# A change to a kernel

A Trainium2 kernel in raw Bass. Each change is traced through the code before it is run; then its result is given, and at the end why.

## The inputs

From the reference program:

~~~python
kernel_name = 'mk_macaron_d1_jaxref_r4_484ca6'
~~~

The reference program's inputs, by name, type and shape:

~~~text
L0_attn_x: float32 [32, 512, 256]
L0_attn_Wq: float32 [256, 256]
L0_attn_Wk: float32 [256, 256]
L0_attn_Wv: float32 [256, 256]
L0_attn_Wf: float32 [256, 256]
L0_attn_g_norm_w: float32 [64]
L0_attn_Wo: float32 [256, 256]
L0_ffn_m1: float32 [256, 64]
L0_ffn_m2: float32 [64, 16, 64]
L0_ffn_mb: float32 [16, 64]
L0_ffn_w1: float32 [256, 16, 64]
L0_ffn_w2: float32 [64, 16, 256]
L0_ffn_b2: float32 [256]
~~~

## The kernel

This version passes the check below. Parts that the changes do not touch are left out, as marked.

~~~python
from contextlib import ExitStack
import concourse.bass as bass
from concourse import mybir
P = 128
class Tile:
    def __init__(self, n0, base, tiles, i=None, unroll=2):
        self.n = n0 if i is None else i * unroll + n0
        self.row = self.n - base
        self.slot = n0 % 2
        self.half = n0 // 2 if i is None else i * (unroll // 2) + n0 // 2
        self.ring = n0 % 4
        self.chunk = (n0 - base) % 4
        self.seq = (n0 - base) // 4 if i is None else i * (unroll // 4) + (n0 - base) // 4
        self.last = base + tiles
    def has(self, lag):
        return not isinstance(self.n, int) or 0 <= self.n - lag < self.last
def after(eng, sem, tile, lag=0):
    if tile.has(lag):
        eng.wait_ge(sem, tile.n + (1 - lag))
def after_dma(eng, sems, tile, lag=0):
    if tile.has(lag):
        eng.wait_ge(sems[tile.slot], tile.half * 16 + 16 * (1 - lag // 2))
def after_ring_dma(eng, sems, tile, lag=0):
    if tile.has(lag):
        eng.wait_ge(sems[tile.ring], tile.seq * 16 + 16 * (1 - lag // 4))
def pipeline(eng, stages, tiles, base, unroll, longest_lag):
    stages = [(*entry, 0)[:3] for entry in stages]
    low = min(o for _, o, _ in stages)
    high = max(o for _, o, _ in stages)
    def step(s, i=None):
        for stage, offset, extra in stages:
            if i is not None or 0 <= s + offset < tiles + extra:
                stage(Tile(base + s + offset, base, tiles, i, unroll))
    start = -(-(longest_lag - low) // unroll) * unroll
    trips = max((tiles - high - start) // unroll, 0)
    for s in range(-high, start):
        step(s)
    if trips:
        with eng.Fori(0, trips) as i:
            for s in range(unroll):
                step(start + s, i)
    for s in range(start + trips * unroll, tiles - low):
        step(s)
def build(nc, a, out, tiles, d_model, d_ff, d2, d_low, heads):
    f32, f16, bf16 = mybir.dt.float32, mybir.dt.float16, mybir.dt.bfloat16
    ALU = mybir.AluOpType
    ACT = mybir.ActivationFunctionType
    AX = mybir.AxisListType
    KD = d_model // P
    KF = d_ff // P
    GROUPS = d_ff // d2
    BANK = 512
    EPS = 1e-5
    S_LOW = 64.0
    S_UP = 64.0
    S_DOWN = 16.0
    FFN_SCALE = 0.5 / (S_UP * S_DOWN)
    FLOOR = -3.0e38
    FAR_BELOW = -(2.0 ** 40)
    S_ATT = 64.0
    HD = d_model // heads
    PAIRS = d_model // P
    CHUNKS = 4
    GATE = 1.0 / 8.0
    QK_SCALE = float(HD) ** -0.5
    MIDDLE = P // 2
    ctx = ExitStack()
    with ctx:
        def sb(name, shape, dt=f32):
            return ctx.enter_context(nc.sbuf_tensor(name, shape, dt))
        def sem(name):
            return ctx.enter_context(nc.semaphore(name))
        def pair(name):
            return [sem(f"{name}0"), sem(f"{name}1")]
        def four(name):
            return [sem(f"{name}{r}") for r in range(4)]
        def psum(scope, name, cols, dt=f32):
            return scope.enter_context(nc.psum_tensor(name, [P, cols], dt))
        ident16 = sb("ident16", [P, P], f16)
        far_ident = sb("far_ident", [P, P], bf16)
        w1_hl = sb("w1_hl", [P, 2, KD, d_ff], f16)
        w2_hl = sb("w2_hl", [P, 2, KF, d_model], f16)
        m1_hl = sb("m1_hl", [P, 2, KD, P], f16)
        m2_high2 = sb("m2_high2", [P, d_ff], f16)
        m2_low_mb = sb("m2_low_mb", [P, d_ff], f16)
        half_b2 = sb("half_b2", [P, d_model])
        restart = sb("restart", [P, d_ff])
        minus_half = sb("minus_half", [P, 1])
        eps_col = sb("eps_col", [P, 1])
        eps_sum_col = sb("eps_sum_col", [P, 1])
        ident32 = sb("ident32", [P, P])
# ... lines 92 to 103 left out
        var_eps = sb("var_eps", [P, 2, 1])
        rstd = sb("rstd", [P, 2, 1])
        xc = sb("xc", [P, 2, d_model])
        xn_hl = sb("xn_hl", [P, 2, 2, d_model], f16)
        xT_hl = sb("xT_hl", [P, 4, 2, KD, P], f16)
        step = sb("step", [P, GROUPS, d2 + 2], bf16)
        low_h1 = sb("low_h1", [P, 2, P], f16)
        names = ["w1", "w2", "m1", "m2", "mb"]
        loaded = {n: sem(f"loaded_{n}") for n in names + ["b2", "wqkfv", "wo", "g"]}
        mb_rows_placed = sem("mb_rows_placed")
        ident_zeroed, ident_made = sem("ident_zeroed"), sem("ident_made")
        far_zeroed = sem("far_zeroed")
        consts_set = sem("consts_set")
        highs_made, lows_made = sem("highs_made"), sem("lows_made")
        mb_chain = sem("mb_chain")
        masks_zeroed, masks_made, wo_scaled = sem("masks_zeroed"), sem("masks_made"), sem("wo_scaled")
        with ExitStack() as staging:
            def st(name, shape, dt=f32):
                return staging.enter_context(nc.sbuf_tensor(name, shape, dt))
            w1_f = st("w1_f", [P, KD, d_ff])
            w2_f = st("w2_f", [P, KF, d_model])
            m1_f = st("m1_f", [P, KD, P])
            m2_f = st("m2_f", [P, d_ff])
            mb_f = st("mb_f", [1, d_ff])
            mb_rest = st("mb_rest", [1, 2, d_ff])
            mb_parts = st("mb_parts", [1, 3, d_ff], f16)
            b2_f = st("b2_f", [P, d_model])
            wqkfv_f = st("wqkfv_f", [P, KD, 4, d_model])
            wo_f = st("wo_f", [P, KD, d_model])
            g_f = st("g_f", [P, 1])
            tri_f = st("tri_f", [P, P])
            half_f = st("half_f", [P, P])
            with nc.Block() as block:
                @block.sync
                def _(sp):
                    sp.dma_start(m1_f[:, :, 0:d_low],
                                 a["m1"].rearrange("(k p) l -> p k l", p=P)).then_inc(loaded["m1"], 16)
                    sp.dma_start(m1_f[:, :, d_low:P],
                                 a["m1"].rearrange("(k p) l -> p k l", p=P)).then_inc(loaded["m1"], 16)
                    for h in range(2):
                        sp.dma_start(m2_f[h * d_low:(h + 1) * d_low, :],
                                     a["m2"].rearrange("l x y -> l (x y)")).then_inc(loaded["m2"], 16)
                    sp.dma_start(mb_f[:, :], a["mb"].rearrange("(a x) y -> a (x y)", a=1)).then_inc(loaded["mb"], 16)
                    sp.dma_start(w1_f[:, :, :],
                                 a["w1"].rearrange("(k p) x y -> p k (x y)", p=P)).then_inc(loaded["w1"], 16)
                    for h in range(2):
                        sp.dma_start(w2_f[h * d2:(h + 1) * d2, :, :],
                                     a["w2"].rearrange("y (c h) d -> h y c d", h=2)[h]).then_inc(loaded["w2"], 16)
                    sp.dma_start(b2_f[:, :], a["b2"].rearrange("(a d) -> a d", a=1).broadcast_to([P, d_model])
                                 ).then_inc(loaded["b2"], 16)
                    for n, w in enumerate(("Wq", "Wk", "Wv", "Wf")):
                        sp.dma_start(wqkfv_f[:, :, n], a[w].rearrange("(k p) d -> p k d", p=P)
                                     ).then_inc(loaded["wqkfv"], 16)
                    sp.dma_start(wo_f[:, :, :], a["Wo"].rearrange("(k p) d -> p k d", p=P)).then_inc(loaded["wo"], 16)
                    for h in range(P // HD):
                        sp.dma_start(g_f[h * HD:(h + 1) * HD, :], a["g"].rearrange("(v a) -> v a", a=1)
                                     ).then_inc(loaded["g"], 16)
                    sp.wait_ge(mb_chain, 5)
                    sp.wait_ge(consts_set, 1)
                    sp.dma_start(m2_low_mb[d_low:d_low + 3, :], mb_parts[0:1, :, :]).then_inc(mb_rows_placed, 16)
                    sp.wait_ge(mb_rows_placed, 16)
                @block.gpsimd
                def _(pool):
                    nc.gpsimd.memset(ident16[:, :], 0.0).then_inc(ident_zeroed, 1)
                    pool.wait_ge(ident_zeroed, 1)
                    nc.gpsimd.affine_select(out=ident16[:, :], in_=ident16[:, :], compare_op=ALU.not_equal,
                                            fill=1.0, base=0, pattern=[[-1, P]],
                                            channel_multiplier=1).then_inc(ident_made, 1)
                    nc.gpsimd.memset(far_ident[:, :], 0.0).then_inc(far_zeroed, 1)
                    pool.wait_ge(far_zeroed, 1)
                    nc.gpsimd.affine_select(out=far_ident[:, :], in_=far_ident[:, :], compare_op=ALU.not_equal,
                                            fill=FAR_BELOW, base=0, pattern=[[-1, P]],
                                            channel_multiplier=1).then_inc(ident_made, 1)
                    nc.gpsimd.memset(minus_half[:, :], -0.5)
                    nc.gpsimd.memset(eps_col[:, :], EPS)
                    nc.gpsimd.memset(eps_sum_col[:, :], EPS * HD)
                    nc.gpsimd.memset(restart[:, :], 0.0).then_inc(ident_zeroed, 1)
                    pool.wait_ge(ident_zeroed, 2)
                    nc.gpsimd.memset(restart[:, 0:d_ff:d2], FLOOR).then_inc(ident_made, 1)
                    nc.gpsimd.memset(ident32[:, :], 0.0).then_inc(masks_zeroed, 1)
                    pool.wait_ge(masks_zeroed, 1)
                    nc.gpsimd.affine_select(out=ident32[:, :], in_=ident32[:, :], compare_op=ALU.not_equal,
                                            fill=1.0, base=0, pattern=[[-1, P]],
                                            channel_multiplier=1).then_inc(masks_made, 1)
                    nc.gpsimd.memset(causal[:, :], 1.0).then_inc(masks_zeroed, 1)
                    pool.wait_ge(masks_zeroed, 2)
                    nc.gpsimd.affine_select(out=causal[:, :], in_=causal[:, :], compare_op=ALU.is_ge,
                                            fill=0.0, base=0, pattern=[[1, P]],
                                            channel_multiplier=-1).then_inc(masks_made, 1)
                    nc.gpsimd.memset(half_f[:, :], 1.0).then_inc(masks_zeroed, 1)
                    pool.wait_ge(masks_zeroed, 3)
                    nc.gpsimd.affine_select(out=half_f[:, :], in_=half_f[:, :], compare_op=ALU.is_ge,
                                            fill=0.0, base=MIDDLE - 1, pattern=[[0, P]],
                                            channel_multiplier=-1).then_inc(masks_made, 1)
                    pool.wait_ge(masks_made, 3)
                    nc.gpsimd.tensor_scalar(early16[:, :], half_f[:, :], GATE, None, ALU.mult)
                    nc.gpsimd.tensor_scalar(late16[:, :], half_f[:, :], -GATE, GATE, ALU.mult, ALU.add)
                    nc.gpsimd.tensor_tensor(tri_f[:, :], causal[:, :], half_f[:, :],
                                            ALU.subtract).then_inc(masks_made, 1)
                    pool.wait_ge(masks_made, 4)
                    nc.gpsimd.tensor_scalar(ramp16[:, :], tri_f[:, :], GATE, None, ALU.mult)
                    nc.gpsimd.memset(own_head[:, :], 0.0).then_inc(masks_zeroed, 1)
                    pool.wait_ge(masks_zeroed, 4)
                    for h in range(P // HD):
                        nc.gpsimd.memset(own_head[h * HD:(h + 1) * HD, h * HD:(h + 1) * HD], 1.0
                                         ).then_inc(masks_made, 1)
                @block.scalar
                def _(act):
                    nc.scalar.preload_act_table_set("natural_log_exp_and_others")
                    act.wait_ge(loaded["m1"], 32)
                    nc.scalar.activation(m1_hl[:, 0], m1_f[:, :, :], ACT.Copy, scale=S_LOW).then_inc(highs_made, 1)
                    act.wait_ge(loaded["m2"], 32)
                    nc.scalar.activation(m2_high2[:, :], m2_f[:, :], ACT.Copy, scale=S_LOW).then_inc(highs_made, 1)
                    act.wait_ge(loaded["w1"], 16)
                    nc.scalar.activation(w1_hl[:, 0], w1_f[:, :, :], ACT.Copy, scale=S_UP).then_inc(highs_made, 1)
                    act.wait_ge(loaded["w2"], 32)
                    nc.scalar.activation(w2_hl[:, 0], w2_f[:, :, :], ACT.Copy, scale=S_DOWN).then_inc(highs_made, 1)
                    act.wait_ge(loaded["b2"], 16)
                    nc.scalar.activation(half_b2[:, :], b2_f[:, :], ACT.Copy, scale=0.5).then_inc(highs_made, 1)
                    act.wait_ge(loaded["wqkfv"], 64)
                    nc.scalar.activation(wqkfv_hl[:, 0], wqkfv_f[:, :, :, :].rearrange("p k n d -> p k (n d)"),
                                         ACT.Copy, scale=S_ATT).then_inc(highs_made, 1)
                    act.wait_ge(wo_scaled, 1)
                    nc.scalar.activation(wo_hl[:, 0], wo_f[:, :, :], ACT.Copy, scale=S_ATT).then_inc(highs_made, 1)
                @block.vector
                def _(dve):
                    nc.vector.memset(step[:, :, :], 0.0)
                    nc.vector.memset(m2_low_mb[d_low:P, :], 0.0).then_inc(consts_set, 1)
                    nc.vector.memset(low_h1[d_low:P, :, :], S_LOW)
                    dve.wait_ge(loaded["mb"], 16)
                    nc.vector.tensor_scalar(mb_parts[:, 0], mb_f[:, :], S_LOW, None, ALU.mult).then_inc(mb_chain, 1)
                    dve.wait_ge(mb_chain, 1)
                    nc.vector.scalar_tensor_tensor(mb_rest[:, 0], mb_f[:, :], S_LOW, mb_parts[:, 0],
                                                   ALU.mult, ALU.subtract).then_inc(mb_chain, 1)
                    dve.wait_ge(mb_chain, 2)
                    nc.vector.tensor_copy(mb_parts[:, 1], mb_rest[:, 0]).then_inc(mb_chain, 1)
                    dve.wait_ge(mb_chain, 3)
                    nc.vector.tensor_sub(mb_rest[:, 1], mb_rest[:, 0], mb_parts[:, 1]).then_inc(mb_chain, 1)
                    dve.wait_ge(mb_chain, 4)
                    nc.vector.tensor_copy(mb_parts[:, 2], mb_rest[:, 1]).then_inc(mb_chain, 1)
                    dve.wait_ge(highs_made, 1)
                    nc.vector.scalar_tensor_tensor(m1_hl[:, 1], m1_f[:, :, :], S_LOW, m1_hl[:, 0],
                                                   ALU.mult, ALU.subtract)
                    dve.wait_ge(highs_made, 2)
                    nc.vector.scalar_tensor_tensor(m2_low_mb[0:d_low, :], m2_f[0:d_low, :], S_LOW,
                                                   m2_high2[0:d_low, :], ALU.mult, ALU.subtract)
                    dve.wait_ge(highs_made, 3)
                    nc.vector.scalar_tensor_tensor(w1_hl[:, 1], w1_f[:, :, :], S_UP, w1_hl[:, 0],
                                                   ALU.mult, ALU.subtract)
                    dve.wait_ge(highs_made, 4)
                    nc.vector.scalar_tensor_tensor(w2_hl[:, 1], w2_f[:, :, :], S_DOWN, w2_hl[:, 0],
                                                   ALU.mult, ALU.subtract)
                    dve.wait_ge(highs_made, 6)
                    nc.vector.scalar_tensor_tensor(wqkfv_hl[:, 1],
                                                   wqkfv_f[:, :, :, :].rearrange("p k n d -> p k (n d)"), S_ATT,
                                                   wqkfv_hl[:, 0], ALU.mult, ALU.subtract)
                    dve.wait_ge(loaded["wo"], 16)
                    dve.wait_ge(loaded["g"], 32)
                    nc.vector.tensor_scalar(wo_f[:, :, :], wo_f[:, :, :], g_f[:, :], None,
                                            ALU.mult).then_inc(wo_scaled, 1)
                    dve.wait_ge(highs_made, 7)
                    nc.vector.scalar_tensor_tensor(wo_hl[:, 1], wo_f[:, :, :], S_ATT, wo_hl[:, 0],
                                                   ALU.mult, ALU.subtract)
        class Norm:
# ... lines 268 to 274 left out
            def load(self, sp, t, src_t):
                after(sp, self.centred, t, lag=2)
                sp.dma_start(x_in[:, t.slot], src_t[t.row]).then_inc(self.loaded[t.slot], 16)
            def stats(self, dve, t):
                after(dve, self.centred, t, lag=2)
                after(dve, self.var_eps_made, t, lag=2)
                after_dma(dve, self.loaded, t)
                nc.vector.bn_stats(stats[:, t.slot], x_in[:, t.slot]).then_inc(self.stats_made, 1)
            def aggregate(self, dve, t):
                if isinstance(t.n, int):
                    after(dve, self.stats_made, t)
                nc.vector.bn_aggr(moments[:, t.slot], stats[:, t.slot]).then_inc(self.moments_made, 1)
            def centre(self, pool, t):
# ... lines 288 to 294 left out
                nc.gpsimd.tensor_tensor(xc[:, t.slot], x_in[:, t.slot],
                                        moments[:, t.slot, 0:1].broadcast_to([P, d_model]), ALU.subtract).then_inc(self.centred, 1)
            def high(self, act, t):
                after(act, self.rstd_made, t)
                after(act, self.centred, t)
                after(act, self.xT_done, t, lag=2)
                nc.scalar.activation(xn_hl[:, t.slot, 0], xc[:, t.slot], ACT.Copy,
                                     scale=rstd[:, t.slot]).then_inc(self.high_made, 1)
            def low(self, dve, t):
                after(dve, self.high_made, t)
                nc.vector.scalar_tensor_tensor(xn_hl[:, t.slot, 1], xc[:, t.slot], rstd[:, t.slot],
                                               xn_hl[:, t.slot, 0], ALU.mult,
                                               ALU.subtract).then_inc(self.low_made, 1)
            def transpose(self, pe, t, xT_ps):
                after(pe, self.low_made, t)
                after(pe, self.xT_made, t, lag=1)
                for part in range(2):
                    for k in range(KD):
                        at = (part * KD + k) * P
                        last = nc.tensor.transpose(xT_ps[:, at:at + P],
                                                   xn_hl[:, t.slot, part, k * P:(k + 1) * P], ident16[:, :])
                last.then_inc(self.xT_done, 1)
            def evacuate(self, act, t, xT_ps):
                after(act, self.xT_done, t)
                nc.scalar.activation(xT_hl[:, t.ring], xT_ps, ACT.Copy).then_inc(self.xT_made, 1)
        def three(dst, left, right, blocks):
            last = None
            for k in range(blocks):
                for lp, rp in ((0, 0), (0, 1), (1, 0)):
                    last = nc.tensor.matmul(dst, left(lp, k), right(rp, k), start=(k == 0 and lp == rp),
                                            stop=(k == blocks - 1 and lp == 1))
            return last
        def ffn_phase(src, dst, base):
            src_t = src.rearrange("(t p) d -> t p d", p=P)
            dst_t = dst.rearrange("(t p) d -> t p d", p=P)
            UNROLL, LONGEST_LAG = 8, 4
            scope = ExitStack()
            def fb(name, shape, dt=f32):
                return scope.enter_context(nc.sbuf_tensor(f"{name}_{base}", shape, dt))
# ... lines 334 to 339 left out
            PER_BANK = BANK // P
# ... lines 341 to 344 left out
            with nc.Block() as block:
                @block.sync
                def _(sp):
                    def load_residual(t):
                        after(sp, out_made, t, lag=2)
                        sp.dma_start(x_res[:, t.slot], src_t[t.row]).then_inc(res_loaded[t.slot], 16)
                    def store(t):
                        after(sp, out_made, t)
                        sp.dma_start(dst_t[t.row], x_out[:, t.slot]).then_inc(out_stored[t.slot], 16)
                    pipeline(sp, [(lambda t: norm.load(sp, t, src_t), 6), (load_residual, 0), (store, -2)],
                             tiles, base, UNROLL, LONGEST_LAG)
                    for s in range(2):
                        sp.wait_ge(out_stored[s], 16 * (base + tiles) // 2)
                @block.gpsimd
                def _(pool):
                    def add_bias(t):
                        after_dma(pool, res_loaded, t)
                        nc.gpsimd.tensor_tensor(x_res[:, t.slot], x_res[:, t.slot], half_b2[:, :],
                                                ALU.add).then_inc(res_biased, 1)
                    pipeline(pool, [(add_bias, -1), (lambda t: norm.centre(pool, t), 5)],
                             tiles, base, UNROLL, LONGEST_LAG)
                @block.scalar
                def _(act):
                    def mid_high(t):
                        after(act, mid_picked, t)
                        after(act, res_done, t, lag=2)
                        nc.scalar.activation(midT_hl[:, t.slot, 0], mid_ps[t.slot][:, :], ACT.Relu
                                             ).then_inc(mid_high_made, 1)
                    def low_high(t):
                        after(act, low_done, t)
                        after(act, logits_done, t, lag=2)
                        nc.scalar.activation(low_hl[:, t.slot], low_ps, ACT.Copy).then_inc(low_high_made, 1)
                        nc.scalar.activation(low_h1[0:d_low, t.slot], low_ps[0:d_low, :],
                                             ACT.Copy).then_inc(low_h1_made, 1)
                    def evacuate_xT(t):
                        after(act, mid_picked, t, lag=4)
                        norm.evacuate(act, t, xT_ps)
                    pipeline(act, [(lambda t: norm.high(act, t), 4), (low_high, 2), (mid_high, 0),
                                   (evacuate_xT, 3)],
                             tiles, base, UNROLL, LONGEST_LAG)
                @block.vector
                def _(dve):
                    groups = runmax[:, :].rearrange("p (g d) -> p g d", g=GROUPS)
                    def first_max(t):
                        after(dve, logits_done, t)
                        nc.vector.tensor_tensor_scan(runmax[:, :], restart[:, :], logits_ps[:, :], FLOOR,
                                                     ALU.add, ALU.max).then_inc(runmax_made, 1)
                    def reached(t):
                        after(dve, runmax_made, t)
                        nc.vector.tensor_tensor(step[:, :, 1:d2 + 1], groups,
                                                groups[:, :, d2 - 1:d2].broadcast_to([P, GROUPS, d2]),
                                                ALU.is_equal).then_inc(step_made, 1)
                    def reject(t):
                        after(dve, step_made, t)
                        after(dve, mid_picked, t, lag=2)
                        nc.vector.tensor_tensor(
                            unpicked[:, t.slot].rearrange("p (g d) -> p g d", g=GROUPS),
                            step[:, :, 0:d2], step[:, :, 1:d2 + 1],
                            ALU.is_ge).then_inc(unpicked_made, 1)
                    def mid_low(t):
                        after(dve, mid_high_made, t)
                        nc.vector.scalar_tensor_tensor(midT_hl[:, t.slot, 1], mid_ps[t.slot][:, :], 0.0,
                                                       midT_hl[:, t.slot, 0], ALU.max,
                                                       ALU.subtract).then_inc(mid_low_made, 1)
                    def low_low(t):
                        after(dve, low_high_made, t)
                        nc.vector.tensor_tensor(low_hl[d_low:P, t.slot], low_ps[d_low:P, :],
                                                low_hl[d_low:P, t.slot], ALU.subtract).then_inc(low_low_made, 1)
                    def finish(t):
                        after(dve, res_done, t)
                        after(dve, res_biased, t)
                        after_dma(dve, out_stored, t, lag=2)
                        nc.vector.scalar_tensor_tensor(x_out[:, t.slot],
                                                       res_ps[:, 0:d_model], FFN_SCALE,
                                                       x_res[:, t.slot], ALU.mult, ALU.add).then_inc(out_made, 1)
                    pipeline(dve, [(finish, -2), (lambda t: norm.stats(dve, t), 5), (low_low, 2),
                                   (first_max, 1), (reached, 1),
                                   (lambda t: norm.aggregate(dve, t), 5), (lambda t: norm.low(dve, t), 4),
                                   (reject, 1), (mid_low, 0)],
                             tiles, base, UNROLL, LONGEST_LAG)
                @block.tensor
                def _(pe):
                    def mask_logits(t):
                        after(pe, low_low_made, t)
                        after(pe, low_h1_made, t)
                        after(pe, runmax_made, t, lag=1)
                        for c in range(2):
                            cols = slice(c * BANK, (c + 1) * BANK)
                            nc.tensor.matmul(logits_ps[:, cols], low_hl[:, t.slot], m2_high2[:, cols],
                                             start=True, stop=False)
                            last = nc.tensor.matmul(logits_ps[:, cols], low_h1[:, t.slot], m2_low_mb[:, cols],
                                                    start=False, stop=True)
                        last.then_inc(logits_done, 1)
                    def up(t):
                        after(pe, mid_low_made, t, lag=2)
                        for c in range(KF):
                            cols = slice(c * P, (c + 1) * P)
                            for k in range(KD):
                                for wp, xp in ((0, 0), (0, 1), (1, 0)):
                                    nc.tensor.matmul(mid_ps[t.slot][:, cols], w1_hl[:, wp, k, cols],
                                                     xT_hl[:, t.ring, xp, k],
                                                     start=(c % PER_BANK == 0 and k == 0 and wp == xp),
                                                     stop=False, skip_group_check=True)
                    def pick(t):
                        after(pe, unpicked_made, t)
                        for c in range(KF):
                            cols = slice(c * P, (c + 1) * P)
                            last = nc.tensor.matmul(mid_ps[t.slot][:, cols], unpicked[:, t.slot, cols],
                                                    far_ident[:, :], start=False, stop=True,
                                                    skip_group_check=True)
                        last.then_inc(mid_picked, 1)
                    def low_rank(t):
                        after(pe, norm.xT_made, t)
                        after(pe, low_low_made, t, lag=1)
                        after(pe, low_h1_made, t, lag=1)
                        three(low_ps, lambda p, k: m1_hl[:, p, k], lambda p, k: xT_hl[:, t.ring, p, k],
                              KD).then_inc(low_done, 1)
                    def down(t):
                        after(pe, mid_low_made, t)
                        after(pe, out_made, t, lag=1)
                        three(res_ps[:, 0:d_model],
                              lambda p, k: midT_hl[:, t.slot, p, k], lambda p, k: w2_hl[:, p, k],
                              KF).then_inc(res_done, 1)
                    def transpose_x(t):
                        after(pe, low_h1_made, t, lag=1)
                        after(pe, low_low_made, t, lag=1)
                        norm.transpose(pe, t, xT_ps)
                    pipeline(pe, [(mask_logits, 1), (low_rank, 2), (up, 0), (pick, 0), (transpose_x, 3),
                                  (down, -1)],
                             tiles, base, UNROLL, LONGEST_LAG)
            scope.close()
        def project_phase(src, projected):
            src_t = src.rearrange("(t p) d -> t p d", p=P)
            base, UNROLL, LONGEST_LAG = 0, 4, 4
            D = d_model
# ... lines 480 to 484 left out
            qkfv_out = scope.enter_context(nc.sbuf_tensor("qkfv_out", [P, 4, 4, D], f32))
# ... lines 486 to 489 left out
            with nc.Block() as block:
                @block.sync
                def _(sp):
                    def store(t):
                        after(sp, swish_made, t)
                        after(sp, fv_scaled, t)
                        sp.dma_start(projected[t.row], qkfv_out[:, t.ring]).then_inc(qkfv_stored[t.ring], 16)
                    pipeline(sp, [(lambda t: norm.load(sp, t, src_t), 6), (store, 0)],
                             tiles, base, UNROLL, LONGEST_LAG)
                    for r in range(4):
                        sp.wait_ge(qkfv_stored[r], 16 * tiles // 4)
                @block.gpsimd
                def _(pool):
                    pipeline(pool, [(lambda t: norm.centre(pool, t), 5)], tiles, base, UNROLL, LONGEST_LAG)
                @block.vector
                def _(dve):
                    def low(t):
                        after(dve, norm.stats_made, t, lag=-1)
                        norm.low(dve, t)
                    pipeline(dve, [(lambda t: norm.stats(dve, t), 5), (low, 4),
                                   (lambda t: norm.aggregate(dve, t), 5)],
                             tiles, base, UNROLL, LONGEST_LAG)
                @block.scalar
                def _(act):
                    nc.scalar.preload_act_table_set("silu_and_others")
                    def evacuate_xT(t):
                        after(act, fv_projected, t, lag=4)
                        norm.evacuate(act, t, xT_ps[t.slot])
                    def swish(t):
                        after(act, qk_projected, t)
                        after_ring_dma(act, qkfv_stored, t, lag=4)
                        nc.scalar.activation(qkfv_out[:, t.ring, 0:2],
                                             bank_qk[t.slot][:, :].rearrange("p (n d) -> p n d", n=2),
                                             ACT.Silu, scale=1.0 / S_ATT).then_inc(swish_made, 1)
                    def scale_fv(t):
                        after(act, fv_projected, t)
                        nc.scalar.activation(qkfv_out[:, t.ring, 2:4],
                                             bank_fv[t.slot][:, :].rearrange("p (n d) -> p n d", n=2),
                                             ACT.Copy, scale=1.0 / S_ATT).then_inc(fv_scaled, 1)
                    pipeline(act, [(lambda t: norm.high(act, t), 4), (evacuate_xT, 2), (swish, 0), (scale_fv, 0)],
                             tiles, base, UNROLL, LONGEST_LAG)
                @block.tensor
                def _(pe):
                    def transpose_x(t):
                        norm.transpose(pe, t, xT_ps[t.slot])
                    def project_qk(t):
                        after(pe, norm.xT_made, t)
                        after(pe, swish_made, t, lag=2)
                        for a in range(PAIRS):
                            cols = slice(a * P, (a + 1) * P)
                            three(bank_qk[t.slot][:, cols], lambda p, k: wqkfv_hl[:, p, k, cols],
                                  lambda p, k: xT_hl[:, t.ring, p, k], KD)
                        three(bank_qk[t.slot][:, D:2 * D], lambda p, k: xT_hl[:, t.ring, p, k],
                              lambda p, k: wqkfv_hl[:, p, k, D:2 * D], KD).then_inc(qk_projected, 1)
                    def project_fv(t):
                        after(pe, fv_scaled, t, lag=2)
                        three(bank_fv[t.slot][:, :], lambda p, k: xT_hl[:, t.ring, p, k],
                              lambda p, k: wqkfv_hl[:, p, k, 2 * D:4 * D], KD).then_inc(fv_projected, 1)
                    pipeline(pe, [(project_qk, 0), (transpose_x, 3), (project_fv, 0)],
                             tiles, base, UNROLL, LONGEST_LAG)
            scope.close()
        def attention_phase(src, projected, dst):
# ... lines 552 to 554 left out
            D = d_model
            scope = ExitStack()
            def fb(name, shape, dt=f32):
                return scope.enter_context(nc.sbuf_tensor(name, shape, dt))
# ... lines 559 to 603 left out
            S = {n: sem(n) for n in (
# ... lines 605 to 613 left out
            def heads_of(ap):
                return ap.rearrange("p (h m) -> p h m", h=heads)
            def pairs_of(ap):
                return ap.rearrange("p (a c) -> p a c", a=PAIRS)
            def per_head(ap):
                return ap.rearrange("p (h a) -> p h a", a=1).broadcast_to([P, heads, HD])
            LATER = range(1, CHUNKS)
            EARLIER = range(0, CHUNKS - 1)
            def after_chunk(eng, sem, t, counted, lag=0):
                chunk = (t.chunk - lag) % CHUNKS
                if chunk in counted and t.has(lag):
                    seq = t.seq + (t.chunk - lag) // CHUNKS
                    eng.wait_ge(sem, seq * len(counted) + chunk - counted[0] + 1)
            def after_last_chunk(eng, sem, t, counted, lag):
                if (t.chunk - lag) % CHUNKS not in counted:
                    lag += 1
                after_chunk(eng, sem, t, counted, lag)
            with nc.Block() as block:
                @block.sync
                def _(sp):
                    def load_gate(t):
                        after(sp, S["gate_logsig"], t, lag=4)
                        sp.dma_start(gate[:, t.ring], projected[t.row, :, 3]).then_inc(gate_loaded[t.ring], 16)
                    def load_qkv(t):
                        after(sp, S["o_done"], t, lag=4)
                        sp.dma_start(qkv[:, t.ring], projected[t.row, :, 0:3]).then_inc(qkv_loaded[t.ring], 16)
                    def load_residual(t):
                        after(sp, S["att_res_added"], t, lag=2)
                        sp.dma_start(x_res[:, t.slot], src_t[t.row]).then_inc(res_loaded[t.slot], 16)
                    def store(t):
                        after(sp, S["att_res_added"], t)
                        sp.dma_start(dst_t[t.row], x_out[:, t.slot]).then_inc(out_stored[t.slot], 16)
                    pipeline(sp, [(load_residual, -3), (load_qkv, 2), (load_gate, 6), (store, -4)],
                             tiles, base, UNROLL, LONGEST_LAG)
                    for s in range(2):
                        sp.wait_ge(out_stored[s], 16 * tiles // 2)
                @block.gpsimd
                def _(pool):
                    def gate_low(t):
                        after(pool, S["gate_high"], t)
                        nc.gpsimd.tensor_tensor(gate_hl[:, t.ring, 1], logsig[:, t.slot], gate_hl[:, t.ring, 0],
                                                ALU.subtract).then_inc(S["gate_low"], 1)
                    def own_decay(t):
                        if t.chunk:
                            after_chunk(pool, S["decay_rows_made"], t, LATER)
                            after_chunk(pool, S["Hk_made"], t, LATER, lag=4)
                            nc.gpsimd.tensor_tensor(
                                pairs_of(decay_own[:, t.ring]), pairs_of(decay_rows[:, t.ring]),
                                own_head[:, :].rearrange("p (a c) -> p a c", a=1).broadcast_to([P, PAIRS, P]),
                                ALU.mult).then_inc(S["decay_own_made"], 1)
                    def weight(t):
                        after(pool, S["prob_made"], t)
                        after(pool, S["PtT_done"], t, lag=2)
                        nc.gpsimd.tensor_tensor(Pt[:, t.slot], prob[:, t.slot], expG[:, t.ring],
                                                ALU.mult).then_inc(S["Pt_made"], 1)
                    def rms(t):
                        after(pool, S["o_sum_made"], t)
                        nc.gpsimd.tensor_tensor(o_sum_eps[:, t.slot], o_sum[:, t.slot],
                                                eps_sum_col[:, :].broadcast_to([P, heads]),
                                                ALU.add).then_inc(S["o_sum_eps_made"], 1)
                        after(pool, S["o_sum_eps_made"], t)
                        nc.gpsimd.tensor_tensor(o_rms[:, t.slot], o_sum_eps[:, t.slot],
                                                minus_half[:, :].broadcast_to([P, heads]),
                                                ALU.pow).then_inc(S["o_rms_made"], 1)
                        after(pool, S["o_rms_made"], t)
                        after(pool, S["o_low_made"], t, lag=2)
                        nc.gpsimd.tensor_tensor(heads_of(o_norm[:, t.slot]), heads_of(o_raw[:, t.slot]),
                                                per_head(o_rms[:, t.slot]), ALU.mult).then_inc(S["o_norm_made"], 1)
                    pipeline(pool, [(rms, -2), (weight, 0), (gate_low, 4), (own_decay, 2)],
                             tiles, base, UNROLL, LONGEST_LAG)
# ... lines 684 to 686 left out
                    def gate_abs(t):
                        after_ring_dma(act, gate_loaded, t)
                        nc.scalar.activation(absgate[:, t.slot], gate[:, t.ring], ACT.Abs
                                             ).then_inc(S["gate_abs"], 1)
# ... lines 691 to 738 left out
                    def evacuate_PtT(t):
                        after(act, S["PtT_done"], t)
                        after(act, S["o_done"], t, lag=2)
                        nc.scalar.activation(PtT[:, t.slot], pairs_of(PtT_ps), ACT.Copy).then_inc(S["PtT_made"], 1)
                    def square(t):
                        after(act, S["o_raw_made"], t)
                        after(act, S["o_sum_made"], t, lag=2)
                        nc.scalar.activation(o_sq[:, t.slot], o_raw[:, t.slot], ACT.Square
                                             ).then_inc(S["o_sq_made"], 1)
# ... lines 748 to 752 left out
                    def evacuate_oT(t):
                        after(act, S["oT_done"], t)
                        after(act, S["proj_done"], t, lag=2)
                        nc.scalar.activation(oT[:, t.slot], oT_ps, ACT.Copy).then_inc(S["oT_made"], 1)
# ... lines 757 to 799 left out
                    def invert_totals(t):
                        after(dve, S["prob_made"], t)
                        nc.vector.reciprocal(inv_total[:, t.slot], total[:, t.slot]
                                             ).then_inc(S["inv_total_made"], 1)
# ... lines 804 to 840 left out
                    def sum_squares(t):
                        after(dve, S["o_sq_made"], t)
                        nc.vector.tensor_reduce(o_sum[:, t.slot], heads_of(o_sq[:, t.slot]), AX.X, ALU.add
                                                ).then_inc(S["o_sum_made"], 1)
                    def o_low(t):
                        after(dve, S["o_high_made"], t)
                        nc.vector.tensor_tensor(o_hl[:, t.slot, 1], o_norm[:, t.slot], o_hl[:, t.slot, 0],
                                                ALU.subtract).then_inc(S["o_low_made"], 1)
                    def finish(t):
                        after(dve, S["proj_done"], t)
                        after_dma(dve, res_loaded, t)
                        after_dma(dve, out_stored, t, lag=2)
                        nc.vector.scalar_tensor_tensor(x_out[:, t.slot], out_ps, HD ** 0.5 / S_ATT,
                                                       x_res[:, t.slot], ALU.mult, ALU.add
                                                       ).then_inc(S["att_res_added"], 1)
# ... lines 856 to 974 left out
                                  (read_out, -1), (transpose_Pt, 0)],
                             tiles, base, UNROLL, LONGEST_LAG)
            scope.close()
        norm = Norm("ffn")
        res_loaded, out_stored = pair("res_loaded"), pair("out_stored")
        low_done, low_high_made = sem("low_done"), sem("low_high_made")
        low_h1_made, low_low_made = sem("low_h1_made"), sem("low_low_made")
        logits_done, runmax_made, step_made = sem("logits_done"), sem("runmax_made"), sem("step_made")
        unpicked_made, mid_picked = sem("unpicked_made"), sem("mid_picked")
        mid_high_made, mid_low_made = sem("mid_high_made"), sem("mid_low_made")
        res_done, res_biased, out_made = sem("res_done"), sem("res_biased"), sem("out_made")
        x1 = nc.dram_tensor("x1", [tiles * P, d_model], f32, kind="Internal").ap()
        x2 = nc.dram_tensor("x2", [tiles * P, d_model], f32, kind="Internal").ap()
        ffn_phase(a["x"], x1, 0)
        projected = nc.dram_tensor("projected", [tiles, P, 4, d_model], f32, kind="Internal").ap()
# ... lines 990 to 992 left out
INPUTS = {
# ... lines 994 to 997 left out
def kernel(**inputs):
# ... lines 999 to 1004 left out
    for short, name in INPUTS.items():
# ... lines 1006 to 1010 left out
        a[short] = nc.dram_tensor(f"in_{name}", arr.shape, _mybir.dt.from_np(arr.dtype), kind="ExternalInput").ap()
    tokens, d_model = arrays["in_L0_attn_x"].shape
    d_low, groups, d2 = arrays["in_L0_ffn_m2"].shape
    heads = d_model // arrays["in_L0_attn_g_norm_w"].shape[0]
    out = nc.dram_tensor("out", (tokens, d_model), _mybir.dt.float32, kind="ExternalOutput").ap()
# ... lines 1016 to 1019 left out
~~~

## The check

Each version is built for the chip and then run in the instruction-level simulator with its race detector on. The run must end, and the outputs must be finite and agree with the reference within bounds. A version can fail by a data race, a semaphore race, a deadlock, NaN or inf, wrong values, a read of memory that it has not written, or a refusal by the build. The simulator fills memory that was never written with NaN and refuses most reads of bytes that still belong to an earlier tile. The race detector takes semaphore waits and drains, with what follows from them, as order. Queue order serves between TensorE's matmuls and transposes, except in the row-tile case below; on another engine it does not order a compute instruction's write after an earlier compute instruction's read, whatever the distance. It also counts as data races, when nothing orders them, two engines on one PSUM bank and 32-partition quadrant, reads included; two matmuls from different row tiles of one tiling mode into one bank and quadrant; and two Pool instructions in which different Q7 cores both read or both write the same 16 partitions, the cores being counted from each operand's start partition. A wait on an engine's compute instruction covers its earlier compute instructions. Most reads of SBUF or PSUM bytes last written under another tensor's name are refused, padding included.

## Change 1, to the kernel above

~~~diff
--- before.py
+++ after.py
@@ -82,7 +82,8 @@
         w2_hl = sb("w2_hl", [P, 2, KF, d_model], f16)
         m1_hl = sb("m1_hl", [P, 2, KD, P], f16)
         m2_high2 = sb("m2_high2", [P, d_ff], f16)
-        m2_low_mb = sb("m2_low_mb", [P, d_ff], f16)
+        m2_low2 = sb("m2_low2", [P, d_ff], f16)
+        mb_rows = sb("mb_rows", [P, d_ff])
         half_b2 = sb("half_b2", [P, d_model])
         restart = sb("restart", [P, d_ff])
         minus_half = sb("minus_half", [P, 1])
@@ -107,15 +108,12 @@
         xn_hl = sb("xn_hl", [P, 2, 2, d_model], f16)
         xT_hl = sb("xT_hl", [P, 4, 2, KD, P], f16)
         step = sb("step", [P, GROUPS, d2 + 2], bf16)
-        low_h1 = sb("low_h1", [P, 2, P], f16)
+        low_h2 = sb("low_h2", [P, 2, P], f16)
         names = ["w1", "w2", "m1", "m2", "mb"]
         loaded = {n: sem(f"loaded_{n}") for n in names + ["b2", "wqkfv", "wo", "g"]}
-        mb_rows_placed = sem("mb_rows_placed")
         ident_zeroed, ident_made = sem("ident_zeroed"), sem("ident_made")
         far_zeroed = sem("far_zeroed")
-        consts_set = sem("consts_set")
         highs_made, lows_made = sem("highs_made"), sem("lows_made")
-        mb_chain = sem("mb_chain")
         masks_zeroed, masks_made, wo_scaled = sem("masks_zeroed"), sem("masks_made"), sem("wo_scaled")
         with ExitStack() as staging:
             def st(name, shape, dt=f32):
@@ -124,9 +122,6 @@
             w2_f = st("w2_f", [P, KF, d_model])
             m1_f = st("m1_f", [P, KD, P])
             m2_f = st("m2_f", [P, d_ff])
-            mb_f = st("mb_f", [1, d_ff])
-            mb_rest = st("mb_rest", [1, 2, d_ff])
-            mb_parts = st("mb_parts", [1, 3, d_ff], f16)
             b2_f = st("b2_f", [P, d_model])
             wqkfv_f = st("wqkfv_f", [P, KD, 4, d_model])
             wo_f = st("wo_f", [P, KD, d_model])
@@ -143,7 +138,8 @@
                     for h in range(2):
                         sp.dma_start(m2_f[h * d_low:(h + 1) * d_low, :],
                                      a["m2"].rearrange("l x y -> l (x y)")).then_inc(loaded["m2"], 16)
-                    sp.dma_start(mb_f[:, :], a["mb"].rearrange("(a x) y -> a (x y)", a=1)).then_inc(loaded["mb"], 16)
+                    sp.dma_start(mb_rows[:, :], a["mb"].rearrange("(a x) y -> a (x y)", a=1).broadcast_to([P, d_ff])
+                                 ).then_inc(loaded["mb"], 16)
                     sp.dma_start(w1_f[:, :, :],
                                  a["w1"].rearrange("(k p) x y -> p k (x y)", p=P)).then_inc(loaded["w1"], 16)
                     for h in range(2):
@@ -158,10 +154,6 @@
                     for h in range(P // HD):
                         sp.dma_start(g_f[h * HD:(h + 1) * HD, :], a["g"].rearrange("(v a) -> v a", a=1)
                                      ).then_inc(loaded["g"], 16)
-                    sp.wait_ge(mb_chain, 5)
-                    sp.wait_ge(consts_set, 1)
-                    sp.dma_start(m2_low_mb[d_low:d_low + 3, :], mb_parts[0:1, :, :]).then_inc(mb_rows_placed, 16)
-                    sp.wait_ge(mb_rows_placed, 16)
                 @block.gpsimd
                 def _(pool):
                     nc.gpsimd.memset(ident16[:, :], 0.0).then_inc(ident_zeroed, 1)
@@ -228,25 +220,14 @@
                 @block.vector
                 def _(dve):
                     nc.vector.memset(step[:, :, :], 0.0)
-                    nc.vector.memset(m2_low_mb[d_low:P, :], 0.0).then_inc(consts_set, 1)
-                    nc.vector.memset(low_h1[d_low:P, :, :], S_LOW)
                     dve.wait_ge(loaded["mb"], 16)
-                    nc.vector.tensor_scalar(mb_parts[:, 0], mb_f[:, :], S_LOW, None, ALU.mult).then_inc(mb_chain, 1)
-                    dve.wait_ge(mb_chain, 1)
-                    nc.vector.scalar_tensor_tensor(mb_rest[:, 0], mb_f[:, :], S_LOW, mb_parts[:, 0],
-                                                   ALU.mult, ALU.subtract).then_inc(mb_chain, 1)
-                    dve.wait_ge(mb_chain, 2)
-                    nc.vector.tensor_copy(mb_parts[:, 1], mb_rest[:, 0]).then_inc(mb_chain, 1)
-                    dve.wait_ge(mb_chain, 3)
-                    nc.vector.tensor_sub(mb_rest[:, 1], mb_rest[:, 0], mb_parts[:, 1]).then_inc(mb_chain, 1)
-                    dve.wait_ge(mb_chain, 4)
-                    nc.vector.tensor_copy(mb_parts[:, 2], mb_rest[:, 1]).then_inc(mb_chain, 1)
+                    nc.vector.tensor_scalar(mb_rows[:, :], mb_rows[:, :], S_LOW * S_LOW, None, ALU.mult)
                     dve.wait_ge(highs_made, 1)
                     nc.vector.scalar_tensor_tensor(m1_hl[:, 1], m1_f[:, :, :], S_LOW, m1_hl[:, 0],
                                                    ALU.mult, ALU.subtract)
                     dve.wait_ge(highs_made, 2)
-                    nc.vector.scalar_tensor_tensor(m2_low_mb[0:d_low, :], m2_f[0:d_low, :], S_LOW,
-                                                   m2_high2[0:d_low, :], ALU.mult, ALU.subtract)
+                    nc.vector.scalar_tensor_tensor(m2_low2[:, :], m2_f[:, :], S_LOW, m2_high2[:, :],
+                                                   ALU.mult, ALU.subtract)
                     dve.wait_ge(highs_made, 3)
                     nc.vector.scalar_tensor_tensor(w1_hl[:, 1], w1_f[:, :, :], S_UP, w1_hl[:, 0],
                                                    ALU.mult, ALU.subtract)
@@ -365,22 +346,25 @@
                              tiles, base, UNROLL, LONGEST_LAG)
                 @block.scalar
                 def _(act):
+                    act.wait_ge(logits_opened, 1 if base == 0 else 2)
                     def mid_high(t):
                         after(act, mid_picked, t)
                         after(act, res_done, t, lag=2)
                         nc.scalar.activation(midT_hl[:, t.slot, 0], mid_ps[t.slot][:, :], ACT.Relu
                                              ).then_inc(mid_high_made, 1)
+                    def seed_logits(t):
+                        after(act, runmax_made, t, lag=1)
+                        nc.scalar.activation(logits_ps[:, :], mb_rows[:, :], ACT.Copy).then_inc(logits_seeded, 1)
                     def low_high(t):
                         after(act, low_done, t)
                         after(act, logits_done, t, lag=2)
                         nc.scalar.activation(low_hl[:, t.slot], low_ps, ACT.Copy).then_inc(low_high_made, 1)
-                        nc.scalar.activation(low_h1[0:d_low, t.slot], low_ps[0:d_low, :],
-                                             ACT.Copy).then_inc(low_h1_made, 1)
+                        nc.scalar.activation(low_h2[:, t.slot], low_ps, ACT.Copy).then_inc(low_h2_made, 1)
                     def evacuate_xT(t):
                         after(act, mid_picked, t, lag=4)
                         norm.evacuate(act, t, xT_ps)
                     pipeline(act, [(lambda t: norm.high(act, t), 4), (low_high, 2), (mid_high, 0),
-                                   (evacuate_xT, 3)],
+                                   (evacuate_xT, 3), (seed_logits, 2)],
                              tiles, base, UNROLL, LONGEST_LAG)
                 @block.vector
                 def _(dve):
@@ -424,16 +408,23 @@
                              tiles, base, UNROLL, LONGEST_LAG)
                 @block.tensor
                 def _(pe):
+                    for c in range(2):
+                        last = nc.tensor.matmul(logits_ps[:, c * BANK:(c + 1) * BANK], m2_high2[:, 0:P],
+                                                m2_high2[:, 0:BANK], start=True, stop=True)
+                    last.then_inc(logits_opened, 1)
                     def mask_logits(t):
                         after(pe, low_low_made, t)
-                        after(pe, low_h1_made, t)
-                        after(pe, runmax_made, t, lag=1)
+                        after(pe, low_h2_made, t)
+                        after(pe, logits_seeded, t)
                         for c in range(2):
                             cols = slice(c * BANK, (c + 1) * BANK)
                             nc.tensor.matmul(logits_ps[:, cols], low_hl[:, t.slot], m2_high2[:, cols],
-                                             start=True, stop=False)
-                            last = nc.tensor.matmul(logits_ps[:, cols], low_h1[:, t.slot], m2_low_mb[:, cols],
-                                                    start=False, stop=True)
+                                             start=False, stop=False, skip_group_check=True)
+                        for c in range(2):
+                            cols = slice(c * BANK, (c + 1) * BANK)
+                            rows = slice(c * d_low, (c + 1) * d_low)
+                            last = nc.tensor.matmul(logits_ps[:, cols], low_h2[rows, t.slot], m2_low2[rows, cols],
+                                                    start=False, stop=True, skip_group_check=True)
                         last.then_inc(logits_done, 1)
                     def up(t):
                         after(pe, mid_low_made, t, lag=2)
@@ -456,7 +447,7 @@
                     def low_rank(t):
                         after(pe, norm.xT_made, t)
                         after(pe, low_low_made, t, lag=1)
-                        after(pe, low_h1_made, t, lag=1)
+                        after(pe, low_h2_made, t, lag=1)
                         three(low_ps, lambda p, k: m1_hl[:, p, k], lambda p, k: xT_hl[:, t.ring, p, k],
                               KD).then_inc(low_done, 1)
                     def down(t):
@@ -466,10 +457,10 @@
                               lambda p, k: midT_hl[:, t.slot, p, k], lambda p, k: w2_hl[:, p, k],
                               KF).then_inc(res_done, 1)
                     def transpose_x(t):
-                        after(pe, low_h1_made, t, lag=1)
+                        after(pe, low_h2_made, t, lag=1)
                         after(pe, low_low_made, t, lag=1)
                         norm.transpose(pe, t, xT_ps)
-                    pipeline(pe, [(mask_logits, 1), (low_rank, 2), (up, 0), (pick, 0), (transpose_x, 3),
+                    pipeline(pe, [(low_rank, 2), (mask_logits, 1), (up, 0), (pick, 0), (transpose_x, 3),
                                   (down, -1)],
                              tiles, base, UNROLL, LONGEST_LAG)
             scope.close()
@@ -978,7 +969,8 @@
         norm = Norm("ffn")
         res_loaded, out_stored = pair("res_loaded"), pair("out_stored")
         low_done, low_high_made = sem("low_done"), sem("low_high_made")
-        low_h1_made, low_low_made = sem("low_h1_made"), sem("low_low_made")
+        low_h2_made, low_low_made = sem("low_h2_made"), sem("low_low_made")
+        logits_opened, logits_seeded = sem("logits_opened"), sem("logits_seeded")
         logits_done, runmax_made, step_made = sem("logits_done"), sem("runmax_made"), sem("step_made")
         unpicked_made, mid_picked = sem("unpicked_made"), sem("mid_picked")
         mid_high_made, mid_low_made = sem("mid_high_made"), sem("mid_low_made")
~~~

### Trace

1. The hunks, in order.
- `m2_low_mb` becomes `m2_low2` (f16, all P rows); new `mb_rows` [P, d_ff] f32 in SBUF.
- `low_h1` becomes `low_h2`; `mb_rows_placed`, `consts_set`, `mb_chain` and the `mb_*` staging tensors go.
- SP: `mb` is broadcast into `mb_rows` on `loaded["mb"]`; the placing DMA and its waits go.
- DVE setup: `mb_rows` scaled in place by `S_LOW * S_LOW`; `m2_low2` made on all 128 rows; two memsets go.
- ACT in `ffn_phase`: wait on `logits_opened`; new `seed_logits` at offset 2 writes `logits_ps`; `low_h2` copied on all rows.
- PE: two opening matmuls on `logits_ps`; `mask_logits` has `start=False` throughout, waits `logits_seeded` in place of `runmax_made`, and its second pair uses half the rows; `low_rank` moves ahead of `mask_logits`.
- New semaphores `logits_opened`, `logits_seeded`, `low_h2_made`.

The PSUM allocation of `ffn_phase` (lines 334 to 344), part of `centre`, and the second call of `ffn_phase` are left out, so bank placement is not traced.

2. Setup. `mb_rows` is written by the DMA, read in place after `dve.wait_ge(loaded["mb"], 16)`, and next read by ACT in a later `nc.Block()`. `m2_low2` reads `m2_f` and `m2_high2` after `highs_made` 2, which ACT raises after `loaded["m2"]` 32; both cover 128 rows since `m1_f[:, :, d_low:P]` gives d_low = 64. The removed waits guarded only removed tensors. The DMA source repeats, the destination does not. With `logits_ps` two banks, d_ff = 1024, so `mb_rows` adds 4096 bytes per partition while `mb_f`, `mb_rest`, `mb_parts` free 18432 during staging; growth is small.

3. Values. Old sum: `low_hl`·`m2_high2` over 128 rows gives (high+low)·m2 high; `low_h1` rows 0..63 times m2 low; rows 64..66 give 64 × 64·mb. New: seed 4096·mb, the same first product, and 64 rows of `low_h2`·`m2_low2`. Rows 64..127 of `low_ps` duplicate rows 0..63 because m1 is loaded twice, and `low_low` rewrites only `low_hl`, so `low_h2[64:128]` holds the high part. `m2_low2[64:128]` duplicates likewise. The two sums are equal.

4. Does the seed survive the matmul? The Trainium skill, "PSUM — Partial Sum Buffer", states that a matmul without the start flag adds to engine-written data where the written-bit is set and overwrites where it is clear. The opening matmuls write 128 partitions × 512 columns of each bank with `start=True`, setting every bit. No later printed matmul has `start=True` on `logits_ps`, and 1024 fp32 columns fill both banks. ACT's first seed follows `logits_opened` (1, then 2 for the second phase). Each seed replaces all 1024 columns, so tiles do not add up.

5. Row tiles. The 64-row matmuls use rows 0..63 into bank c=0 and rows 64..127 into bank c=1: different row tiles, different banks. Both operands start at the same partition. The preceding 128-row matmuls into the same banks belong to another tiling mode. For tile n+1 the same rows go to the same bank. Different row tiles of one mode never meet in one bank.

6. Order of accesses to `logits_ps`. seed(n) waits `runmax_made >= n`, the scan of tile n−1 complete, which itself followed `logits_done >= n`. `mask_logits(n)` waits `logits_seeded >= n+1`, which carries the dropped `runmax_made` wait. `first_max(n)` waits `logits_done >= n+1`. For n = 0 the lag wait is skipped and `logits_opened` orders the seed. The chain seed, matmuls, scan, seed is closed. `low_h2` slot reuse is held by `after(act, logits_done, t, lag=2)`.

7. Does the new placement form a cycle? Per step s:
- ACT: high(s+4), low_high(s+2), mid_high(s), evacuate_xT(s+3), seed(s+2).
- DVE: finish(s−2), stats(s+5), low_low(s+2), first_max(s+1), reached(s+1), aggregate(s+5), low(s+4), reject(s+1), mid_low(s).
- PE: low_rank(s+2), mask_logits(s+1), up(s), pick(s), transpose_x(s+3), down(s−1).

First steps. s = −4: high(0), low(0). s = −3: PE transpose_x(0), ACT evacuate(0). s = −2: PE low_rank(0); ACT low_high(0); DVE low_low(0); PE transpose_x(1) waits `low_h2_made >= 1` and `low_low_made >= 1`, both met; ACT evacuate(1), seed(0) without a wait.

s = −1: PE low_rank(1) needs `xT_made >= 2`, met. ACT low_high(1) needs `low_done >= 2`. PE mask_logits(0) needs `logits_seeded >= 1`, met at s = −2. DVE low_low(1), first_max(0). PE transpose_x(2), ACT evacuate(2), seed(1) needs `runmax_made >= 1`, given by first_max(0) in the same step, which waits on nothing behind the seed.

8. General step, s = 0 and on. low_high(s+2) waits `low_done` of s+2 (first PE stage) and `logits_done` of tile s (previous step). low_low(s+2) follows. mask_logits(s+1) waits on items of step s−1 only, seed(s+1) among them. first_max(s+1) follows it. pick(s) needs reject(s) from step s−1. up(s) needs mid_low(s−2). mid_high(s) follows pick(s) and down(s−2) from step s−1. transpose_x(s+3) waits low_low(s+2), `low_h2_made`, low(s+3) of step s−1. evacuate(s+3) follows; seed(s+2) waits first_max(s+1), fourth on DVE, whose predecessors need down(s−2) and low_high(s+2), all earlier. Every wait points back in this order; no cycle. At the tail, seed(tiles−1) falls at s = tiles−3 and mask_logits(tiles−1) at s = tiles−2. Both phases count `logits_seeded` once per tile, so `base` counts agree. Offsets low and high of ACT (0, 4) and PE (−1, 3) are unchanged, as are the loop bounds.

9. Does swapping `low_rank` ahead lose an order? Its destination `low_ps` is guarded by its own waits on `low_low_made` and `low_h2_made` at lag 1. Its `xT_hl` ring slot is rewritten by evacuate(n+4) after `mid_picked` of n, later on PE than low_rank(n). ACT and DVE on `low_ps`: `low_low(n)` waits only `low_high_made`, raised by the first copy, while the second copy (`low_h2`) follows on ACT with no wait.

10. That last point needs the partitions. Before: the second copy read `low_ps[0:d_low, :]`, quadrants 0 and 1, and DVE read `low_ps[d_low:P, :]`, quadrants 2 and 3; disjoint. Now the second copy reads `low_ps` whole, quadrants 0 to 3. For tile 0: ACT copy one raises `low_high_made` to 1; DVE starts reading partitions 64..127; ACT copy two reads partitions 64..127 of the same columns. `low_low` has no wait on `low_h2_made`; its earlier DVE waits (finish, stats) concern older ACT work. ACT's copy two waits on nothing from DVE. Two engines read one bank and quadrant unordered, which the check counts as a race, reads included.

11. Weighing. Values, written-bits, row tiles and the wait graph close. The unordered pair of ScalarE `low_h2` copy and VectorE `low_low` on `low_ps` quadrants 2 and 3 is present on every schedule from tile 0, step −2, before the first seeded matmul. A build refusal of the 64-row matmuls or of the unstarted group is possible but shown by no printed line. The forecast is a PSUM bank conflict reported as a data race.

Verdict before the run: it fails with a data race (chance of passing: 4 in 100).

### Result

The version failed with a data race.

~~~text
PsumBankConflict: PSUM bank conflict (core 0): DVE READ(front_ps_0) and the earlier Activation READ(front_ps_0) both use PSUM bank 6, partitions 64-95, and nothing orders them: the earlier instruction is Activation instruction #13 and engine DVE is only synchronized with Activation instructions through #12.
Prior Instruction I-679 : ACT Activation out=[dt.float16@low_h2_set:[[256, 128], [1, 128]]] in=[dt.float32@front_ps_0_set+256:[[512, 128], [1, 128]], 0, 1, 0] func=ActivationFunctionType.Copy  update:S[low_h2_made]++1
Current Instruction I-1100 : DVE TensorTensor wait:S[low_high_made]>=1 out=[dt.float16@low_hl_0_set+16384:[[256, 64], [1, 128]]] in=[dt.float32@front_ps_0_set+33024:[[512, 64], [1, 128]], dt.float16@low_hl_0_set+16384:[[256, 64], [1, 128]]] op=AluOpType.subtract  update:S[low_low_made]++1
~~~

## Trying a fix

Step 10 found this. Activation #13 is the whole-row `low_h2` copy. The DVE TensorTensor is `low_low`, whose `low_high_made` wait stops at #12, the first copy. Partitions 64-95 of bank 6 lie in `low_ps[d_low:P, :]`. `low_low` must wait on `low_h2_made`, which covers both copies.

~~~diff
--- before.py
+++ after.py
@@ -392,5 +392,5 @@
                                                        ALU.subtract).then_inc(mid_low_made, 1)
                     def low_low(t):
-                        after(dve, low_high_made, t)
+                        after(dve, low_h2_made, t)
                         nc.vector.tensor_tensor(low_hl[d_low:P, t.slot], low_ps[d_low:P, :],
                                                 low_hl[d_low:P, t.slot], ALU.subtract).then_inc(low_low_made, 1)
~~~

The wait puts both ACT reads of `low_ps` before the DVE read, and still covers the write of `low_hl` that `low_low` updates. No cycle arises: the second copy directly follows the first on ACT and waits for nothing on DVE. The reverse side is held by `low_rank` and its lag-1 waits. What remains is a fault hidden so far, in the seeded accumulation, the 64-row matmuls or the rounding of the logits; the traced arithmetic and ordering favour a pass. Chance of passing: 84 in 100.

The patched version passed the check.

The pass confirms that waiting on `low_h2_made` orders the pair and that no second fault lay behind it in the check; the patched version was not run on a chip. It cures the fault and keeps the whole change. The only overlap it removes is that of `low_low` with the second copy, which was the fault. No printed line now waits on `low_high_made`. Issuing the `low_h2` copy first in `low_high` would let the old wait cover both.

## Why change 1 failed

The rule is the check's: two engines on one bank and quadrant race unless something orders them, reads included. Before the change the second copy read `low_ps[0:d_low, :]`, in other quadrants than VectorE's read. The Trainium skill, "PSUM — Partial Sum Buffer", agrees: two such reads at the same time raise a collision error and mostly return wrong data, so on a chip the results would be at risk whenever the two overlap (not run on a chip).

The trace in hindsight. Step 10 decided it, on the suspicion raised in step 9. The patched version differs in one wait only, which settles step 11's doubt: the build accepts the 64-row matmuls and the group without a start flag. Its pass agrees with steps 3 to 8 in the simulator, not on a chip. Step 2 inferred d_ff = 1024 and d_low = 64 from the slices, and step 4 took `logits_ps` to fill two banks of its own; the PSUM allocation was left out. The message confirms 64.

To carry over. When a change widens the partition range of a PSUM access, list every other engine's access to that bank and check that something orders the two in each newly shared quadrant, reads against reads included. Where a stage issues two reads with separate semaphores, a wait on the first does not cover the second. If the second shares a quadrant with the other engine's access, it needs an order of its own; in disjoint quadrants, as before the change, it needs none.
